# Residual add of the binary projection moved from GpSimd to the vector engine, for all of the first run and the last block of the second

A Trainium2 kernel in raw Bass, reviewed for correctness before it was run.

## The reference

~~~python
import numpy as np
import jax
import jax.numpy as jnp
def _softmax(x, axis=-1):
    return jax.nn.softmax(x, axis=axis)
def _gelu(x):
    return jax.nn.gelu(x, approximate=True)
def _silu(x):
    return jax.nn.silu(x)
def _sigmoid(x):
    return jax.nn.sigmoid(x)
def _layernorm(x, axis=-1, eps=1e-05):
    m = jnp.mean(x, axis=axis, keepdims=True)
    v = jnp.var(x, axis=axis, keepdims=True)
    return (x - m) / jnp.sqrt(v + eps)
def _scatter_add(tgt, idx, src, axis=0):
    return tgt.at[idx].add(src)
def _segment_sum(src, seg, n):
    return jax.ops.segment_sum(src, seg, n)
kernel_name = 'mk_macaron_d2_jaxref_r4_085720'
def setup_inputs(seed: int=0):
    np.random.seed(seed)
    _w = jnp.asarray
    def _L0_attn_setup():
        import jax, jax.numpy as jnp
        import numpy as np
        D_MODEL = 256
        NUM_HEADS = 16
        HEAD_DIM = D_MODEL // NUM_HEADS
        CHUNK = 64
        B, T = (4, 1024)
        def l2norm(x, eps=1e-06):
            return x * jax.lax.rsqrt(jnp.sum(x * x, axis=-1, keepdims=True) + eps)
        def _forward(x, Wq, Wk, Wv, Wg, Wo, Wb, Wa, dt_bias, A_log, norm_w):
            Bb, Tt, D = x.shape
            H, K, C = (NUM_HEADS, HEAD_DIM, CHUNK)
            n = Tt // C
            q = l2norm((x @ Wq).reshape(Bb, Tt, H, K)) / np.sqrt(K)
            k = l2norm((x @ Wk).reshape(Bb, Tt, H, K))
            v = (x @ Wv).reshape(Bb, Tt, H, K)
            gate = (x @ Wg).reshape(Bb, Tt, H, K)
            beta = jax.nn.sigmoid(x @ Wb)
            decay = -jnp.exp(A_log)[None, None, :] * jax.nn.softplus(x @ Wa + dt_bias)
            q = jnp.transpose(q, (0, 2, 1, 3)).astype(jnp.float32)
            k = jnp.transpose(k, (0, 2, 1, 3)).astype(jnp.float32)
            v = jnp.transpose(v, (0, 2, 1, 3)).astype(jnp.float32)
            beta_h = jnp.transpose(beta, (0, 2, 1))[..., None]
            v = v * beta_h
            k_beta = k * beta_h
            q = q.reshape(Bb, H, n, C, K)
            k = k.reshape(Bb, H, n, C, K)
            v = v.reshape(Bb, H, n, C, K)
            k_beta = k_beta.reshape(Bb, H, n, C, K)
            g = jnp.cumsum(jnp.transpose(decay, (0, 2, 1)).reshape(Bb, H, n, C), axis=-1)
            tril = jnp.tril(jnp.ones((C, C), bool))
            strict = jnp.tril(jnp.ones((C, C), bool), -1)
            diff = g[..., :, None] - g[..., None, :]
            L = jnp.where(tril, jnp.exp(jnp.where(tril, diff, 0.0)), 0.0)
            P = jnp.where(strict, jnp.einsum('bhncd,bhnmd->bhncm', k_beta, k) * L, 0.0)
            Ainv = jnp.eye(C, dtype=P.dtype) + P
            Pk = P
            for _ in range(int(np.ceil(np.log2(C))) - 1):
                Pk = Pk @ Pk
                Ainv = Ainv + Pk @ Ainv
            v = Ainv @ v
            k_cumdecay = Ainv @ (k_beta * jnp.exp(g)[..., None])
            def step(S, inp):
                q_i, k_i, v_i, kcd_i, g_i, L_i = inp
                attn = jnp.where(tril, jnp.einsum('bhck,bhmk->bhcm', q_i, k_i) * L_i, 0.0)
                v_new = v_i - kcd_i @ S
                o_i = q_i * jnp.exp(g_i)[..., None] @ S + attn @ v_new
                g_last = g_i[..., -1:]
                S_new = S * jnp.exp(g_last)[..., None] + jnp.einsum('bhck,bhcd->bhkd', k_i * jnp.exp(g_last - g_i)[..., None], v_new)
                return (S_new, o_i)
            to_scan = lambda a: jnp.moveaxis(a, 2, 0)
            S0 = jnp.zeros((Bb, H, K, K), jnp.float32)
            _, o = jax.lax.scan(step, S0, (to_scan(q), to_scan(k), to_scan(v), to_scan(k_cumdecay), to_scan(g), to_scan(L)))
            o = jnp.transpose(o, (1, 0, 3, 2, 4)).reshape(Bb, Tt, H, K)
            o = o * jax.lax.rsqrt(jnp.mean(o * o, axis=-1, keepdims=True) + 1e-05) * norm_w
            o = o * jax.nn.silu(gate)
            return o.reshape(Bb, Tt, D) @ Wo
        key = jax.random.key(seed)
        ks = jax.random.split(key, 10)
        s = 1.0 / np.sqrt(D_MODEL)
        inp = {'x': jax.random.normal(ks[0], (B, T, D_MODEL), jnp.float32), 'Wq': jax.random.normal(ks[1], (D_MODEL, D_MODEL), jnp.float32) * s, 'Wk': jax.random.normal(ks[2], (D_MODEL, D_MODEL), jnp.float32) * s, 'Wv': jax.random.normal(ks[3], (D_MODEL, D_MODEL), jnp.float32) * s, 'Wg': jax.random.normal(ks[4], (D_MODEL, D_MODEL), jnp.float32) * s, 'Wo': jax.random.normal(ks[5], (D_MODEL, D_MODEL), jnp.float32) * s, 'Wb': jax.random.normal(ks[6], (D_MODEL, NUM_HEADS), jnp.float32) * s, 'Wa': jax.random.normal(ks[7], (D_MODEL, NUM_HEADS), jnp.float32) * s, 'dt_bias': jnp.ones((NUM_HEADS,), jnp.float32), 'A_log': jnp.log(jax.random.uniform(ks[8], (NUM_HEADS,), jnp.float32, 0.001, 16.0)), 'norm_w': jnp.ones((HEAD_DIM,), jnp.float32)}
        return inp
    _L0_attn_in = _L0_attn_setup()
    def _L0_ffn_setup():
        import jax, jax.numpy as jnp
        import numpy as np
        DIM = 256
        HIDDEN = 768
        SCALE = 1.0 / 127.0
        def _dequant(w_int, dtype):
            return w_int.astype(dtype) * jnp.asarray(SCALE, dtype)
        key = jax.random.key(seed)
        k_x, k_g, k_u, k_d = jax.random.split(key, 4)
        x = jax.random.normal(k_x, (4, 512, DIM), dtype=jnp.float32)
        w_gate = jax.random.randint(k_g, (HIDDEN, DIM), -127, 128, dtype=jnp.int32)
        w_up = jax.random.randint(k_u, (HIDDEN, DIM), -127, 128, dtype=jnp.int32)
        w_down = jax.random.randint(k_d, (DIM, HIDDEN), -127, 128, dtype=jnp.int32)
        return {'x': x, 'w_gate': w_gate, 'w_up': w_up, 'w_down': w_down}
    _L0_ffn_in = _L0_ffn_setup()
    def _L1_attn_setup():
        import jax, jax.numpy as jnp
        import numpy as np
        B, L, D, N = (2, 2048, 256, 128)
        EPS = 1e-05
        key = jax.random.key(seed)
        ks = jax.random.split(key, 6)
        x = jax.random.normal(ks[0], (B, L, D), dtype=jnp.float32)
        Lambda_real = jax.random.normal(ks[1], (N,), dtype=jnp.float32)
        Lambda_imag = jax.random.normal(ks[2], (N,), dtype=jnp.float32)
        C_real = jax.random.normal(ks[3], (D, N), dtype=jnp.float32)
        C_imag = jax.random.normal(ks[4], (D, N), dtype=jnp.float32)
        param_D = jax.random.normal(ks[5], (D,), dtype=jnp.float32)
        gamma = jnp.ones((D,), dtype=jnp.float32)
        beta = jnp.zeros((D,), dtype=jnp.float32)
        return {'x': x, 'Lambda_real': Lambda_real, 'Lambda_imag': Lambda_imag, 'C_real': C_real, 'C_imag': C_imag, 'param_D': param_D, 'gamma': gamma, 'beta': beta}
    _L1_attn_in = _L1_attn_setup()
    def _L1_ffn_setup():
        import jax, jax.numpy as jnp
        import numpy as np
        MAX_VAL = 100.0
        key = jax.random.key(seed)
        k1, k2, k3 = jax.random.split(key, 3)
        B, S, D_IN, D_OUT = (4, 2048, 256, 256)
        x = jax.random.normal(k1, (B, S, D_IN), dtype=jnp.float32)
        weights = jax.random.normal(k2, (D_OUT, D_IN), dtype=jnp.float32)
        scale = jnp.ones((D_OUT,), dtype=jnp.float32)
        bias = jax.random.normal(k3, (D_OUT,), dtype=jnp.float32)
        return {'x': x, 'weights': weights, 'scale': scale, 'bias': bias}
    _L1_ffn_in = _L1_ffn_setup()
    _d = {'L0_attn_x': _L0_attn_in['x'], 'L0_attn_Wq': _L0_attn_in['Wq'], 'L0_attn_Wk': _L0_attn_in['Wk'], 'L0_attn_Wv': _L0_attn_in['Wv'], 'L0_attn_Wg': _L0_attn_in['Wg'], 'L0_attn_Wo': _L0_attn_in['Wo'], 'L0_attn_Wb': _L0_attn_in['Wb'], 'L0_attn_Wa': _L0_attn_in['Wa'], 'L0_attn_dt_bias': _L0_attn_in['dt_bias'], 'L0_attn_A_log': _L0_attn_in['A_log'], 'L0_attn_norm_w': _L0_attn_in['norm_w'], 'L0_ffn_w_gate': _L0_ffn_in['w_gate'], 'L0_ffn_w_up': _L0_ffn_in['w_up'], 'L0_ffn_w_down': _L0_ffn_in['w_down'], 'L1_attn_Lambda_real': _L1_attn_in['Lambda_real'], 'L1_attn_Lambda_imag': _L1_attn_in['Lambda_imag'], 'L1_attn_C_real': _L1_attn_in['C_real'], 'L1_attn_C_imag': _L1_attn_in['C_imag'], 'L1_attn_param_D': _L1_attn_in['param_D'], 'L1_attn_gamma': _L1_attn_in['gamma'], 'L1_attn_beta': _L1_attn_in['beta'], 'L1_ffn_weights': _L1_ffn_in['weights'], 'L1_ffn_scale': _L1_ffn_in['scale'], 'L1_ffn_bias': _L1_ffn_in['bias']}
    _x0 = _d['L0_attn_x']
    _d['L0_attn_x'] = jax.random.normal(jax.random.fold_in(jax.random.key(seed), 1), (2, 2048, 256), dtype=_x0.dtype)
    del _x0
    return _d
def reference(L0_attn_x, L0_attn_Wq, L0_attn_Wk, L0_attn_Wv, L0_attn_Wg, L0_attn_Wo, L0_attn_Wb, L0_attn_Wa, L0_attn_dt_bias, L0_attn_A_log, L0_attn_norm_w, L0_ffn_w_gate, L0_ffn_w_up, L0_ffn_w_down, L1_attn_Lambda_real, L1_attn_Lambda_imag, L1_attn_C_real, L1_attn_C_imag, L1_attn_param_D, L1_attn_gamma, L1_attn_beta, L1_ffn_weights, L1_ffn_scale, L1_ffn_bias):
    def _L0_attn_ref(x, Wq, Wk, Wv, Wg, Wo, Wb, Wa, dt_bias, A_log, norm_w):
        import jax, jax.numpy as jnp
        import numpy as np
        D_MODEL = 256
        NUM_HEADS = 16
        HEAD_DIM = D_MODEL // NUM_HEADS
        CHUNK = 64
        B, T = (4, 1024)
        def l2norm(x, eps=1e-06):
            return x * jax.lax.rsqrt(jnp.sum(x * x, axis=-1, keepdims=True) + eps)
        def _forward(x, Wq, Wk, Wv, Wg, Wo, Wb, Wa, dt_bias, A_log, norm_w):
            Bb, Tt, D = x.shape
            H, K, C = (NUM_HEADS, HEAD_DIM, CHUNK)
            n = Tt // C
            q = l2norm((x @ Wq).reshape(Bb, Tt, H, K)) / np.sqrt(K)
            k = l2norm((x @ Wk).reshape(Bb, Tt, H, K))
            v = (x @ Wv).reshape(Bb, Tt, H, K)
            gate = (x @ Wg).reshape(Bb, Tt, H, K)
            beta = jax.nn.sigmoid(x @ Wb)
            decay = -jnp.exp(A_log)[None, None, :] * jax.nn.softplus(x @ Wa + dt_bias)
            q = jnp.transpose(q, (0, 2, 1, 3)).astype(jnp.float32)
            k = jnp.transpose(k, (0, 2, 1, 3)).astype(jnp.float32)
            v = jnp.transpose(v, (0, 2, 1, 3)).astype(jnp.float32)
            beta_h = jnp.transpose(beta, (0, 2, 1))[..., None]
            v = v * beta_h
            k_beta = k * beta_h
            q = q.reshape(Bb, H, n, C, K)
            k = k.reshape(Bb, H, n, C, K)
            v = v.reshape(Bb, H, n, C, K)
            k_beta = k_beta.reshape(Bb, H, n, C, K)
            g = jnp.cumsum(jnp.transpose(decay, (0, 2, 1)).reshape(Bb, H, n, C), axis=-1)
            tril = jnp.tril(jnp.ones((C, C), bool))
            strict = jnp.tril(jnp.ones((C, C), bool), -1)
            diff = g[..., :, None] - g[..., None, :]
            L = jnp.where(tril, jnp.exp(jnp.where(tril, diff, 0.0)), 0.0)
            P = jnp.where(strict, jnp.einsum('bhncd,bhnmd->bhncm', k_beta, k) * L, 0.0)
            Ainv = jnp.eye(C, dtype=P.dtype) + P
            Pk = P
            for _ in range(int(np.ceil(np.log2(C))) - 1):
                Pk = Pk @ Pk
                Ainv = Ainv + Pk @ Ainv
            v = Ainv @ v
            k_cumdecay = Ainv @ (k_beta * jnp.exp(g)[..., None])
            def step(S, inp):
                q_i, k_i, v_i, kcd_i, g_i, L_i = inp
                attn = jnp.where(tril, jnp.einsum('bhck,bhmk->bhcm', q_i, k_i) * L_i, 0.0)
                v_new = v_i - kcd_i @ S
                o_i = q_i * jnp.exp(g_i)[..., None] @ S + attn @ v_new
                g_last = g_i[..., -1:]
                S_new = S * jnp.exp(g_last)[..., None] + jnp.einsum('bhck,bhcd->bhkd', k_i * jnp.exp(g_last - g_i)[..., None], v_new)
                return (S_new, o_i)
            to_scan = lambda a: jnp.moveaxis(a, 2, 0)
            S0 = jnp.zeros((Bb, H, K, K), jnp.float32)
            _, o = jax.lax.scan(step, S0, (to_scan(q), to_scan(k), to_scan(v), to_scan(k_cumdecay), to_scan(g), to_scan(L)))
            o = jnp.transpose(o, (1, 0, 3, 2, 4)).reshape(Bb, Tt, H, K)
            o = o * jax.lax.rsqrt(jnp.mean(o * o, axis=-1, keepdims=True) + 1e-05) * norm_w
            o = o * jax.nn.silu(gate)
            return o.reshape(Bb, Tt, D) @ Wo
        return _forward(x, Wq, Wk, Wv, Wg, Wo, Wb, Wa, dt_bias, A_log, norm_w)
    def _L0_ffn_ref(x, w_gate, w_up, w_down):
        import jax, jax.numpy as jnp
        import numpy as np
        DIM = 256
        HIDDEN = 768
        SCALE = 1.0 / 127.0
        def _dequant(w_int, dtype):
            return w_int.astype(dtype) * jnp.asarray(SCALE, dtype)
        wg = _dequant(w_gate, x.dtype)
        wu = _dequant(w_up, x.dtype)
        wd = _dequant(w_down, x.dtype)
        gate = jnp.einsum('bsd,hd->bsh', x, wg)
        up = jnp.einsum('bsd,hd->bsh', x, wu)
        h = jax.nn.silu(gate) * up
        return jnp.einsum('bsh,dh->bsd', h, wd)
    def _L1_attn_ref(x, Lambda_real, Lambda_imag, C_real, C_imag, param_D, gamma, beta):
        import jax, jax.numpy as jnp
        import numpy as np
        B, L, D, N = (2, 2048, 256, 128)
        EPS = 1e-05
        seq_len = x.shape[1]
        mean = jnp.mean(x, axis=-1, keepdims=True)
        var = jnp.mean(jnp.square(x - mean), axis=-1, keepdims=True)
        u = (x - mean) * jax.lax.rsqrt(var + EPS) * gamma + beta
        residual = u * param_D
        Lam = -jnp.exp(Lambda_real) + 1j * jnp.exp(Lambda_imag)
        C = (C_real + 1j * C_imag) * (jnp.exp(Lam) - 1.0) / Lam
        ar = jnp.arange(seq_len, dtype=jnp.float32)
        S = jnp.exp(Lam[:, None] * ar[None, :])
        K = jnp.einsum('hn,nl->lh', C, S).real
        n_fft = seq_len * 2
        u_f = jnp.fft.rfft(u, n=n_fft, axis=-2)
        K_f = jnp.fft.rfft(K, n=n_fft, axis=-2)
        y = jnp.fft.irfft(u_f * K_f, n=n_fft, axis=-2)[..., :seq_len, :]
        return y + residual
    def _L1_ffn_ref(x, weights, scale, bias):
        import jax, jax.numpy as jnp
        import numpy as np
        MAX_VAL = 100.0
        w = (weights >= 0.0).astype(x.dtype) * 2.0 - 1.0
        y = jnp.einsum('bsi,oi->bso', x, w)
        y = y * scale + bias
        y = jnp.clip(y, -MAX_VAL, MAX_VAL)
        return y
    x = L0_attn_x
    x = x + 0.5 * _L0_ffn_ref(_layernorm(x, axis=-1), L0_ffn_w_gate, L0_ffn_w_up, L0_ffn_w_down)
    x = x + _L0_attn_ref(_layernorm(x, axis=-1), L0_attn_Wq, L0_attn_Wk, L0_attn_Wv, L0_attn_Wg, L0_attn_Wo, L0_attn_Wb, L0_attn_Wa, L0_attn_dt_bias, L0_attn_A_log, L0_attn_norm_w)
    x = x + 0.5 * _L0_ffn_ref(_layernorm(x, axis=-1), L0_ffn_w_gate, L0_ffn_w_up, L0_ffn_w_down)
    x = x + 0.5 * _L1_ffn_ref(_layernorm(x, axis=-1), L1_ffn_weights, L1_ffn_scale, L1_ffn_bias)
    x = x + _L1_attn_ref(_layernorm(x, axis=-1), L1_attn_Lambda_real, L1_attn_Lambda_imag, L1_attn_C_real, L1_attn_C_imag, L1_attn_param_D, L1_attn_gamma, L1_attn_beta)
    x = x + 0.5 * _L1_ffn_ref(_layernorm(x, axis=-1), L1_ffn_weights, L1_ffn_scale, L1_ffn_bias)
    return x
_drawn_inputs = setup_inputs
def setup_inputs(seed=0):
    import zlib
    import numpy as np
    out = dict(_drawn_inputs(seed))
    spreads = {'L0_attn_dt_bias': (1.0, 0.2),
     'L0_attn_norm_w': (1.0, 0.2),
     'L1_attn_gamma': (1.0, 0.2),
     'L1_attn_beta': (0.0, 0.1),
     'L1_ffn_scale': (1.0, 0.2)}
    factors = {}
    for name, (base, spread) in spreads.items():
        noise = np.random.default_rng([zlib.crc32(name.encode()), seed]).standard_normal(out[name].shape)
        drawn = base * np.exp(spread * noise) if base else spread * noise
        out[name] = jnp.asarray(drawn.astype(out[name].dtype))
    for name, factor in factors.items():
        out[name] = (out[name] * factor).astype(out[name].dtype)
    return out
~~~

## The kernel before

This version passed the check below.

Parts that the change does not touch are left out, as marked.

~~~python
from contextlib import ExitStack
import concourse.bass as bass
from concourse import mybir
F32 = mybir.dt.float32
F32R = mybir.dt.float32r
I32 = mybir.dt.int32
ALU = mybir.AluOpType
ACT = mybir.ActivationFunctionType
AX_X = mybir.AxisListType.X
P = 128
DM = 256
KD = DM // P
HID = 768
MH = HID // P
NH, HD = 16, 16
G2 = NH * HD // P
BLK = 4
NT = 32
TB = 16
NBLK = NT // BLK
NG = NT * NH
CPG = 16
NLOAD = DM // CPG
TWO_PI_A = 6.28125
TWO_PI_B = 6.283185307179586 - 6.28125
N_CONST = 5 * P + 3 * 32 + 2 + 4 + P + 2
ROUND = 12582912.0
# ... lines 28 to 46 left out
def build(nc, io):
    ctx = ExitStack()
    with ctx:
        def sem(name):
            return ctx.enter_context(nc.semaphore(name))
        def sb(name, cols, dt=F32):
            return ctx.enter_context(nc.sbuf_tensor(name, [P, cols], dt))
        B = Box()
        B.io = io
        B.nc = nc
        B.psum = ctx.enter_context(nc.psum_tensor("psum", [P, 4096], F32))[:]
# ... lines 58 to 87 left out
        B.taps_dram = nc.dram_tensor("taps_scratch", (DM, 2 * P), F32, kind="Internal")
        B.P_dram = nc.dram_tensor("within_scratch", (NT, 65536), F32, kind="Internal")
        B.T_dram = nc.dram_tensor("inverse_scratch", (NT, 65536), F32, kind="Internal")
        B.xT_dram = nc.dram_tensor("turned_scratch", (KD, P * NT * P), F32, kind="Internal")
        B.g_dram = nc.dram_tensor("decay_scratch", (2, NT * NH * P), F32, kind="Internal")
        B.eg_dram = nc.dram_tensor("faded_scratch", (NT, NH * P), F32, kind="Internal")
        B.Kd_dram = nc.dram_tensor("key_scratch", (NT, P * DM), F32, kind="Internal")
        S = Box()
# ... lines 96 to 107 left out
        def phase_memory(kind, shape, within=None):
            mem = ExitStack()
            def take(name, cols):
                return mem.enter_context(nc.sbuf_tensor(f"{kind}_{name}", [P, cols], F32))[:]
            M = Box()
# ... lines 113 to 126 left out
        late = phase_memory("late", late_memory)
        B.X2, B.MV2, B.rows = made["late"].X2, made["late"].MV2, made["late"].rows
        B.rstd2, B.shift2, B.U, B.N2 = made["late"].rstd2, made["late"].shift2, made["late"].U, made["late"].N2
        phase_memory("binary", binary_memory).close()
# ... lines 131 to 220 left out
AHEAD = 3
def first_stats(v, own, B, S, run, b, j):
    if run == 0 and j == 0:
        v.wait_ge(S.x_in[b], 64)
    i = tile_stats(v, own, B, B.X, B.MV, BLK * b + j)
    if j == BLK - 1:
        i.then_inc(S.f_stats, 1)
def first_factors(g, own, B, S, run, b):
    if run == 0 or b >= AHEAD:
        g.wait_ge(S.f_stats, b + 1 if run == 0 else NBLK + b + 1 - AHEAD)
    row_factors(g, own, B, B.MV, BLK * b, BLK * b + BLK).then_inc(S.f_rstd, 1)
def row_factors(g, own, B, MV, t0, t1):
# ... lines 233 to 265 left out
def ffn_order(gate_up, rows, turn, down):
    rows(0)
    turn(0)
    for b in range(NBLK):
        for m in range(MH):
            gate_up(b, m)
            if m == 1:
                if b > 0:
                    down(b - 1)
                if b + 1 < NBLK:
                    rows(b + 1)
            if m == 3 and b + 1 < NBLK:
                turn(b + 1)
    down(NBLK - 1)
def nothing(b):
    pass
def ffn_tensor(pe, B, M, S, run):
    blocks = 0 if run == 0 else NBLK
    base, tiles = MH * blocks, BLK * blocks
    def turn(b):
        turn_block(pe, B, S, M.xn, b, blocks)
    def gate_up(b, m):
# ... lines 288 to 292 left out
        for w, bank, done in ((B.w_gate, B.bank[n % 2], S.gate_mm), (B.w_up, B.bank[2 + n % 2], S.up_mm)):
            if run == 0 and n == 0:
                pe.wait_ge(S.w_ready, 1 if w is B.w_gate else 2)
            if w is B.w_up and n >= 2:
                pe.wait_ge(S.hid, base + n - 1)
            for k in range(KD):
                for hl in range(2):
                    i = pe.matmul(bank[:], w[:, k * HID + m * P:k * HID + (m + 1) * P].bitcast(F32R), M.XT[b % 2][hl][k].bitcast(F32R),
                                  start=(k == 0 and hl == 0), stop=(k == 1 and hl == 1))
            i.then_inc(done, 1)
    def down(b):
        pe.wait_ge(S.hid_lo, base + MH * b + MH)
        if run == 0 and b == 0:
            pe.wait_ge(S.w_ready, 3)
        for j in range(BLK):
# ... lines 308 to 311 left out
            for m in range(MH):
                for hl in range(2):
                    i = pe.matmul(o, M.H[b % 2][hl][:, m * 512 + j * P:m * 512 + (j + 1) * P].bitcast(F32R),
                                  B.w_down[:, m * DM:(m + 1) * DM].bitcast(F32R), start=(m == 0 and hl == 0),
                                  stop=(m == MH - 1 and hl == 1))
            i.then_inc(S.out_mm, 1)
    ffn_order(gate_up, nothing, turn, down)
def ffn_scalar(a, own, B, M, S, run):
    blocks = 0 if run == 0 else NBLK
    base = MH * blocks
    def rows(b):
        if run == 1 and b == 0:
            return
        a.wait_ge(S.f_rstd, blocks + b + 1)
# ... lines 326 to 341 left out
    for b in range(2):
        a.wait_ge(S.f_new, blocks + b + 1)
        if run == 0:
# ... lines 345 to 347 left out
            block_rows(a, B, B.X, B.gates_xn[b], b).then_inc(S.a_xn, 1)
        else:
            block_rows(a, B, B.X, B.binary_xn[b], b).then_inc(S.b_xn, 1)
def ffn_vector(v, own, B, M, S, run):
    blocks = 0 if run == 0 else NBLK
    base, tiles = MH * blocks, BLK * blocks
    def turn(b):
# ... lines 355 to 358 left out
    def gate_up(b, m):
# ... lines 360 to 365 left out
        v.wait_ge(S.hid, base + n + 1)
        if b >= 2 and m == 0:
            v.wait_ge(S.out_mm, tiles + BLK * (b - 1))
        v.tensor_copy(M.H[b % 2][0][:, m * 512:(m + 1) * 512].bitcast(F32R), M.hid[n % 3]).then_inc(S.hid_hi, 1)
        if m >= 2 and b + AHEAD < NBLK:
            first_stats(v, own, B, S, run, b + AHEAD, m - 2)
        if run == 0 and n == MH * (NBLK - 2):
            v.wait_ge(S.raw_in[3], 16)
            own.seq(v.tensor_scalar(M.raw[3], M.raw[3], 0.0, 2.0, ALU.is_ge, ALU.mult))
# ... lines 375 to 381 left out
            v.wait_ge(S.x_new, tiles + t + 1)
            i = tile_stats(v, own, B, B.X, B.MV, t)
        i.then_inc(S.f_done, 1)
    ffn_order(gate_up, nothing, turn, down)
def ffn_gpsimd(g, own, B, M, S, run):
    blocks = 0 if run == 0 else NBLK
    base = MH * blocks
    def new_factors(b):
        g.wait_ge(S.f_done, blocks + b + 1)
        row_factors(g, own, B, B.MV, BLK * b, BLK * b + BLK).then_inc(S.f_new, 1)
    def gate_up(b, m):
        n = MH * b + m
        hi, lo = (M.H[b % 2][hl][:, m * 512:(m + 1) * 512] for hl in range(2))
        g.wait_ge(S.hid_hi, base + n + 1)
        g.tensor_tensor(lo.bitcast(F32R), M.hid[n % 3], hi, ALU.subtract).then_inc(S.hid_lo, 1)
        if m == 1 and b + 2 < NBLK:
            first_factors(g, own, B, S, run, b + 2)
        if m == MH - 1 and b > 0:
            new_factors(b - 1)
    ffn_order(gate_up, nothing, nothing, nothing)
    new_factors(NBLK - 1)
def scaled_rows(a, B, X, dst, t):
    return a.activation(dst, X[:, t, :], ACT.Identity, bias=B.shift[:, t:t + 1], scale=B.rstd[:, t:t + 1])
def block_rows(a, B, X, dst, b):
    for j in range(BLK):
        i = scaled_rows(a, B, X, dst[:, j * DM:(j + 1) * DM], BLK * b + j)
    return i
STATS_LAG, ROOT_LAG, ROWS_LAG, FLIP_LAG = 2, 3, 4, 5
FLIPPED = 2 * (NBLK - FLIP_LAG)
def two(ap):
    return ap.rearrange("p (q d) -> p q d", q=2)
def both_of(ap, k):
    return ap[:, k:NT:TB, :]
def moved_stats(v, own, B, S, b):
    v.wait_ge(S.late_in[b], 64 + 128)
    for t in (2 * b, 2 * b + 1, TB + 2 * b, TB + 2 * b + 1):
        i = tile_stats(v, own, B, B.X2, B.MV2, t)
    i.then_inc(S.m_stats, 1)
def moved_factors(g, own, B, S, b):
    mean, var = (B.MV2[:, :, i].rearrange("p (q t) -> p q t", q=2)[:, :, 2 * b:2 * b + 2] for i in range(2))
    rstd, shift, half = (x.rearrange("p (q t) -> p q t", q=2)[:, :, 2 * b:2 * b + 2] for x in (B.rstd2, B.shift2, B.minus_half[:]))
    g.wait_ge(S.m_stats, b + 1)
    g.tensor_scalar(shift, mean, -1.0, None, ALU.mult)
    own.seq(g.tensor_scalar(rstd, var, 1e-5, None, ALU.add))
    own.seq(g.tensor_tensor(rstd, rstd, half, ALU.pow))
    g.tensor_tensor(shift, shift, rstd, ALU.mult).then_inc(S.m_rstd, 1)
def input_rows(a, B, S, k):
    a.wait_ge(S.m_rstd, k // 2 + 1)
    if k >= 2:
        a.wait_ge(S.n_flip, k - 1)
    for q in range(2):
        t = q * TB + k
        i = a.activation(B.N2[k % 2][:, q * DM:(q + 1) * DM], B.X2[:, t, :], ACT.Identity, bias=B.shift2[:, t:t + 1], scale=B.rstd2[:, t:t + 1])
    i.then_inc(S.n_xn, 1)
def input_flip(pe, B, S, k):
    pe.wait_ge(S.n_xn, k + 1)
    if k >= 2:
        pe.wait_ge(S.n_gamma, k - 1)
    pe.matmul(B.bank[6 + k % 2][:], B.flip, B.N2[k % 2], start=True, stop=True).then_inc(S.n_flip, 1)
def input_strength(v, B, S, k):
    v.wait_ge(S.n_flip, k + 1)
    v.tensor_tensor(both_of(B.U, k), two(B.bank[6 + k % 2][:]), bcast_mid(B.rows[2], 2), ALU.mult).then_inc(S.n_gamma, 1)
def input_offset(v, B, S, k):
    u = both_of(B.U, k)
    v.wait_ge(S.n_gamma, k + 1)
    v.tensor_tensor(u, u, bcast_mid(B.rows[3], 2), ALU.add).then_inc(S.n_u, 1)
def binary_sems(S, sem):
    S.b_stats, S.b_rstd, S.m_stats, S.m_rstd = sem("b_stats"), sem("b_rstd"), sem("m_stats"), sem("m_rstd")
    S.b_xn, S.b_xt_ps, S.b_xt, S.b_mm = sem("b_xn"), sem("b_xt_ps"), sem("b_xt"), sem("b_mm")
    S.b_clip, S.b_x, S.b_weights, S.rows_in = sem("b_clip"), sem("b_x"), sem("b_weights"), sem("rows_in")
    S.late_in = S.x_in
def late_memory(M, take):
    M.X2 = take("X", NT * DM).rearrange("p (t d) -> p t d", t=NT)
    M.MV2 = take("mean_var", 2 * NT).rearrange("p (t two) -> p t two", two=2)
    M.rstd2, M.shift2 = take("rstd", NT), take("shift", NT)
    M.U = take("U", NT * DM).rearrange("p (t d) -> p t d", t=NT)
    M.N2 = [take(f"N2{i}", 2 * DM) for i in range(2)]
    M.rows = [take(f"{n}_row", DM) for n in ("scale", "bias", "gamma", "beta")]
def binary_memory(M, take):
    M.Y = [take(f"Y{i}", 2 * DM) for i in range(4)]
    M.xn = [take(f"xn{i}", BLK * DM) for i in range(2)]
    M.XT = [[take(f"XT{s}{k}", 512) for k in range(KD)] for s in range(3)]
def binary_tensor(pe, B, M, S, run):
    blocks, pairs = run * NBLK, run * NT // 2
    def turn(b):
        pe.wait_ge(S.b_xn, blocks + b + 1)
        for k in range(KD):
            if blocks + b > 0:
                pe.wait_ge(S.b_xt, 2 * (blocks + b - 1) + k + 1)
            for j in range(BLK):
                i = pe.transpose(B.bank[4 + k][:, j * P:(j + 1) * P], M.xn[b % 2][:, j * DM + k * P:j * DM + (k + 1) * P], B.ident)
            i.then_inc(S.b_xt_ps, 1)
    def project(b):
        pe.wait_ge(S.b_xt, 2 * (blocks + b) + 2)
        pe.wait_ge(S.b_weights, 1)
        for h in range(2):
            p = 2 * b + h
            if p >= 4:
                pe.wait_ge(S.b_clip, pairs + p - 3)
            o = B.bank[p % 4]
            for j in range(2):
                for k in range(KD):
                    i = pe.matmul(o[:, j * DM:(j + 1) * DM], M.XT[b % 3][k][:, (2 * h + j) * P:(2 * h + j + 1) * P],
                                  B.w_bin[:, k * DM:(k + 1) * DM], start=(k == 0), stop=(k == KD - 1))
            i.then_inc(S.b_mm, 1)
    turn(0)
    turn(1)
    for b in range(NBLK):
        if run == 0 and b >= FLIP_LAG:
            input_flip(pe, B, S, 2 * (b - FLIP_LAG))
            input_flip(pe, B, S, 2 * (b - FLIP_LAG) + 1)
        project(b)
        if b + 2 < NBLK:
            turn(b + 2)
def binary_scalar(a, own, B, M, S, run):
    blocks, pairs = run * NBLK, run * NT // 2
    X = B.X if run == 0 else B.X2
    def norm(b):
        if run == 1:
            a.wait_ge(S.b_rstd, b + 1)
        block_rows(a, B, X, M.xn[b % 2], b).then_inc(S.b_xn, 1)
    def keep(b):
        for k in range(KD):
            a.wait_ge(S.b_xt_ps, 2 * (blocks + b) + k + 1)
            if b >= 3:
                a.wait_ge(S.b_mm, pairs + 2 * (b - 2))
            a.activation(M.XT[b % 3][k], B.bank[4 + k][:], ACT.Copy).then_inc(S.b_xt, 1)
    if run == 1:
        norm(0)
        norm(1)
    for b in range(NBLK):
        keep(b)
        if b + 2 < NBLK:
            norm(b + 2)
        if run == 0 and b >= ROWS_LAG:
            input_rows(a, B, S, 2 * (b - ROWS_LAG))
            input_rows(a, B, S, 2 * (b - ROWS_LAG) + 1)
def binary_vector(v, own, B, M, S, run):
    pairs = run * NT // 2
    def stats(b):
        for t in range(BLK * b, BLK * b + BLK):
            i = tile_stats(v, own, B, B.X2, B.MV2, t)
        i.then_inc(S.b_stats, 1)
    def weights():
        scale_row, bias_row = B.rows[0], B.rows[1]
        v.wait_ge(S.rows_in, 64)
        for k in range(KD):
            w = B.w_bin[:, k * DM:(k + 1) * DM]
            i = v.scalar_tensor_tensor(out=w, in0=w, scalar=0.5, in1=scale_row, op0=ALU.mult, op1=ALU.mult)
        i.then_inc(S.b_weights, 1)
        own.seq(v.tensor_scalar(bias_row, bias_row, 0.5, None, ALU.mult))
    def clip(b):
        for p in (2 * b, 2 * b + 1):
            v.wait_ge(S.b_mm, pairs + p + 1)
            if p >= 4:
                v.wait_ge(S.b_x, pairs + p - 3)
            y = M.Y[p % 4]
            both = B.bank[p % 4].rearrange("p (j n) -> p j n", j=2)
            own.seq(v.tensor_tensor(y.rearrange("p (j n) -> p j n", j=2), both, bcast_mid(B.rows[1], 2), ALU.add))
            v.tensor_scalar(y, y, -50.0, 50.0, ALU.max, ALU.min).then_inc(S.b_clip, 1)
    if run == 0:
        weights()
    else:
        for b in range(3):
            stats(b)
    for b in range(NBLK):
        if run == 1 and b + 3 < NBLK:
            stats(b + 3)
        if run == 0 and b >= FLIP_LAG:
            input_strength(v, B, S, 2 * (b - FLIP_LAG))
            input_strength(v, B, S, 2 * (b - FLIP_LAG) + 1)
            input_offset(v, B, S, 2 * (b - FLIP_LAG))
            input_offset(v, B, S, 2 * (b - FLIP_LAG) + 1)
        clip(b)
        if run == 0 and b >= STATS_LAG:
            moved_stats(v, own, B, S, b - STATS_LAG)
def binary_gpsimd(g, own, B, M, S, run):
    X = B.X if run == 0 else B.X2
    pairs = run * NT // 2
    def factors(b):
        g.wait_ge(S.b_stats, b + 1)
        row_factors(g, own, B, B.MV2, BLK * b, BLK * b + BLK).then_inc(S.b_rstd, 1)
    if run == 1:
        for b in range(3):
            factors(b)
    for b in range(NBLK):
        if run == 1 and b + 3 < NBLK:
            factors(b + 3)
        if run == 0 and b >= ROOT_LAG:
            moved_factors(g, own, B, S, b - ROOT_LAG)
        for p in (2 * b, 2 * b + 1):
            g.wait_ge(S.b_clip, pairs + p + 1)
            x = X[:, 2 * p:2 * p + 2, :]
            g.tensor_tensor(x, M.Y[p % 4].rearrange("p (j n) -> p j n", j=2), x, ALU.add).then_inc(S.b_x, 1)
def binary_sync(e, B, M, S, run):
    pairs = run * NT // 2
    if run == 0:
        for r, name in zip(B.rows, ("scale", "bias", "gamma", "beta")):
            e.dma_start(r, all_rows(B.io[name], DM)).then_inc(S.rows_in, 16)
        for b in range(NBLK):
            e.wait_ge(S.b_x, pairs + 2 * (b + 1))
            for q in range(4):
                for odd in range(2):
                    t, to = (q % 2) * TB + 2 * b, 64 * odd + 32 * (q // 2)
                    src = B.X[32 * q:32 * q + 32, BLK * b + odd:BLK * b + BLK:2, :]
                    e.dma_start(B.X2[to:to + 32, t:t + 2, :], src).then_inc(S.late_in[b], 16)
        return
    out = B.io["out"].rearrange("(t p) d -> p t d", p=P)
    for b in range(NBLK):
        e.wait_ge(S.b_x, pairs + 2 * (b + 1))
        e.dma_start(out[:, BLK * b:BLK * b + BLK, :], B.X2[:, BLK * b:BLK * b + BLK, :]).then_inc(S.out, 16)
def taps_sems(S, sem):
    S.lam_in = sem("lam_in")
    S.lam_curves, S.lam_parts, S.lam_mm = sem("lam_curves"), sem("lam_parts"), sem("lam_mm")
    S.taps_ready, S.taps_out = sem("taps_ready"), sem("taps_out")
def taps_memory(M, take):
    M.lam, M.Craw, M.work = take("lam", 2), take("Craw", 2 * DM), take("work", 24)
    M.tmp, M.ctmp = take("tmp", 2 * P), take("ctmp", 2 * DM)
def taps_load(e, B, M, S):
    io = B.io
    e.dma_start(M.lam[:, 0:1], io["lam_re"].rearrange("(n a) -> n a", a=1)).then_inc(S.lam_in, 16)
    e.dma_start(M.lam[:, 1:2], io["lam_im"].rearrange("(n a) -> n a", a=1)).then_inc(S.lam_in, 16)
    e.dma_start(M.Craw[:, 0:DM], io["C_re"]).then_inc(S.lam_in, 16)
    e.dma_start(M.Craw[:, DM:], io["C_im"]).then_inc(S.lam_in, 16)
    e.dma_start(M.work[:, 16:18], io["param_D"]).then_inc(S.lam_in, 16)
def taps_store(e, B, M, S):
    e.wait_ge(S.taps_ready, KD)
    e.dma_start(B.taps_dram.ap().rearrange("(k p) n -> p k n", p=P), M.taps).then_inc(S.taps_out, 16)
def taps_exponents(a, own, M, S):
    a.wait_ge(S.lam_in, 80)
    own.seq(a.activation(M.work[:, 0:2], M.lam, ACT.Exp))
    a.activation(M.work[:, 2:3], M.work[:, 0:1], ACT.Exp, scale=-1.0).then_inc(S.lam_curves, 1)
def taps_sines(a, M, S):
    a.wait_ge(S.lam_parts, 1)
    a.activation(M.work[:, 5:6], M.work[:, 4:5], ACT.Sin)
    a.activation(M.work[:, 6:7], M.work[:, 4:5], ACT.Sin, scale=0.5).then_inc(S.lam_curves, 1)
def taps_keep_powers(a, B, S):
    a.wait_ge(S.lam_mm, 1)
    a.activation(B.into_re[:], B.bank[6][:, 0:P], ACT.Copy)
    a.activation(B.into_im[:], B.bank[6][:, P:2 * P], ACT.Copy)
def taps_turn_powers(pe, B, S):
    pe.wait_ge(S.lam_parts, 2)
    pe.transpose(B.bank[6][:, 0:P], B.pow_re[:, 0:P], B.ident)
    pe.transpose(B.bank[6][:, P:2 * P], B.pow_im[:, 0:P], B.ident).then_inc(S.lam_mm, 1)
def taps_products(pe, B, S):
    pe.wait_ge(S.lam_parts, 3)
    for k in range(KD):
        o = B.bank[7][:, k * P:(k + 1) * P]
        pe.matmul(o, B.C_re[:, k * P:(k + 1) * P], B.pow_re[:, 0:P], start=True, stop=False)
        i = pe.matmul(o, B.C_im[:, k * P:(k + 1) * P], B.neg_pow_im[:, 0:P], start=False, stop=True)
    i.then_inc(S.lam_mm, 1)
def taps_angle(v, own, B, M, S):
    seq = own.seq
    def col(k):
        return M.work[:, k:k + 1]
    v.wait_ge(S.lam_curves, 1)
    seq(v.tensor_scalar(col(3), col(1), 1.0 / (TWO_PI_A + TWO_PI_B), ROUND, ALU.mult, ALU.add))
    seq(v.tensor_scalar(col(3), col(3), -ROUND, None, ALU.add))
    seq(v.scalar_tensor_tensor(out=col(4), in0=col(3), scalar=-TWO_PI_A, in1=col(1), op0=ALU.mult, op1=ALU.add))
    seq(v.scalar_tensor_tensor(out=col(4), in0=col(3), scalar=-TWO_PI_B, in1=col(4), op0=ALU.mult, op1=ALU.add))
    v.tensor_scalar(col(4), col(4), 3.1415925, -3.1415925, ALU.min, ALU.max).then_inc(S.lam_parts, 1)
    v.memset(B.pow_re[:, 0:1], 1.0)
    v.memset(B.pow_im[:, 0:1], 0.0)
    v.memset(M.taps, 0.0)
def taps_double(v, own, B, M, first, end):
    seq, w = own.seq, first
    while w < end:
        R, I = B.pow_re[:, 1:1 + w], B.pow_im[:, 1:1 + w]
        br, bi = B.pow_re[:, w:w + 1], B.pow_im[:, w:w + 1]
        v.tensor_scalar(M.tmp[:, 0:w], I, bi, None, ALU.mult)
        seq(v.tensor_scalar(M.tmp[:, P:P + w], I, br, None, ALU.mult))
        v.scalar_tensor_tensor(out=B.pow_re[:, 1 + w:1 + 2 * w], in0=R, scalar=br, in1=M.tmp[:, 0:w], op0=ALU.mult, op1=ALU.subtract)
        seq(v.scalar_tensor_tensor(out=B.pow_im[:, 1 + w:1 + 2 * w], in0=R, scalar=bi, in1=M.tmp[:, P:P + w], op0=ALU.mult, op1=ALU.add))
        w *= 2
def taps_first_powers(v, own, B, M, S):
    seq = own.seq
    def col(k):
        return M.work[:, k:k + 1]
    v.wait_ge(S.lam_curves, 2)
    seq(v.tensor_tensor(col(7), col(6), col(6), ALU.mult))
    seq(v.tensor_scalar(col(7), col(7), -2.0, 1.0, ALU.mult, ALU.add))
    v.tensor_tensor(B.pow_re[:, 1:2], col(7), col(2), ALU.mult)
    seq(v.tensor_tensor(B.pow_im[:, 1:2], col(5), col(2), ALU.mult))
    taps_double(v, own, B, M, 1, 16)
def taps_last_powers(v, own, B, M, S):
    taps_double(v, own, B, M, 16, P)
    own.seq(v.tensor_scalar(B.step_im_neg[:], B.pow_im[:, P:P + 1], -1.0, None, ALU.mult))
    v.tensor_scalar(B.neg_pow_im[:], B.pow_im[:], -1.0, None, ALU.mult).then_inc(S.lam_parts, 1)
    v.tensor_scalar(B.step_diag[:], B.ident, B.pow_im[:, P:P + 1], None, ALU.mult)
    v.tensor_scalar(B.step_diag_neg[:], B.ident, B.step_im_neg[:], None, ALU.mult)
def taps_weights(v, own, B, M, S):
    seq = own.seq
    def col(k):
        return M.work[:, k:k + 1]
    seq(v.tensor_scalar(col(8), B.pow_re[:, 1:2], -1.0, None, ALU.add))
    v.tensor_tensor(col(9), col(0), col(0), ALU.mult)
    seq(v.tensor_tensor(col(10), col(1), col(1), ALU.mult))
    seq(v.tensor_tensor(col(9), col(9), col(10), ALU.add))
    seq(v.reciprocal(col(9), col(9)))
    v.tensor_tensor(col(11), B.pow_im[:, 1:2], col(1), ALU.mult)
    seq(v.tensor_tensor(col(12), col(8), col(0), ALU.mult))
    seq(v.tensor_tensor(col(13), col(11), col(12), ALU.subtract))
    seq(v.tensor_tensor(col(13), col(13), col(9), ALU.mult))
    v.tensor_tensor(col(11), B.pow_im[:, 1:2], col(0), ALU.mult)
    seq(v.tensor_tensor(col(12), col(8), col(1), ALU.mult))
    seq(v.tensor_tensor(col(14), col(11), col(12), ALU.add))
    seq(v.tensor_tensor(col(14), col(14), col(9), ALU.mult))
    seq(v.tensor_scalar(col(14), col(14), -1.0, None, ALU.mult))
    v.tensor_scalar(M.ctmp[:, 0:DM], M.Craw[:, DM:], col(14), None, ALU.mult)
    seq(v.tensor_scalar(M.ctmp[:, DM:], M.Craw[:, DM:], col(13), None, ALU.mult))
    seq(v.scalar_tensor_tensor(out=B.C_re[:], in0=M.Craw[:, 0:DM], scalar=col(13), in1=M.ctmp[:, 0:DM], op0=ALU.mult, op1=ALU.subtract))
    v.scalar_tensor_tensor(out=B.C_im[:], in0=M.Craw[:, 0:DM], scalar=col(14), in1=M.ctmp[:, DM:], op0=ALU.mult, op1=ALU.add).then_inc(S.lam_parts, 1)
def taps_keep(v, own, B, M, S):
    v.wait_ge(S.lam_in, 80)
    for k in range(KD):
        v.wait_ge(S.lam_mm, 2)
        own.seq(v.tensor_copy(M.taps[:, k, P:2 * P], B.bank[7][:, k * P:(k + 1) * P]))
        v.tensor_tensor(M.taps[:, k, P:P + 1], M.taps[:, k, P:P + 1], M.work[:, 16 + k:17 + k], ALU.add).then_inc(S.taps_ready, 1)
QKVG = 4 * DM
SUB = 32
def gates_sems(S, sem):
    S.w_in, S.vec_in = sem("d_w_in"), sem("d_vec_in")
    S.a_xn, S.a_xn2, S.a_xt_ps, S.a_xt = sem("a_xn"), sem("a_xn2"), sem("a_xt_ps"), sem("a_xt")
    S.a_logit, S.a_rows, S.a_turned = sem("a_logit"), sem("a_rows"), sem("a_turned")
    S.a_neg, S.a_exp1, S.a_plus = sem("a_neg"), sem("a_exp1"), sem("a_plus")
    S.a_g, S.a_parts, S.a_faded = sem("a_g"), sem("a_parts"), sem("a_faded")
    S.a_g_ps, S.a_nb_ps, S.a_g_rows = sem("a_g_ps"), sem("a_nb_ps"), sem("a_g_rows")
    S.xt_out, S.g_out = [sem("xt_out0"), sem("xt_out1")], sem("g_out")
    S.a_ln, S.a_decay, S.a_cum, S.a_sum = sem("a_ln"), sem("a_decay"), sem("a_cum"), sem("a_sum")
    S.a_sums, S.a_last = sem("a_sums"), sem("a_last")
def shared_memory(M, take):
    M.w_in = take("w_in", KD * (QKVG + 2 * NH)).rearrange("p (k n) -> p k n", k=KD)
    M.w_out = take("w_out", KD * DM)
    M.nb = [take(f"nb{i}", NG) for i in range(2)]
    M.eg, M.bekd = take("eg", NG), take("bekd", NG)
    M.egl = take("egl", NT * 8)
    M.G = [take(f"G{i}", NH * SUB) for i in range(2)]
def gates_memory(M, take):
    M.xn = [take(f"xn{i}", BLK * DM) for i in range(2)]
    M.g_hiT, M.g_loT, M.egT = (take(n, NG) for n in ("g_hiT", "g_loT", "egT"))
    M.taps = take("taps", KD * 2 * P).rearrange("p (k n) -> p k n", k=KD)
    M.vec = take("vec", 2 * NH + 1)
    M.dt_row, M.A_row, M.nw_col = M.vec[:, 0:NH], M.vec[:, NH:2 * NH], M.vec[:, 2 * NH:]
    M.hexp = take("hexp", G2 * P)
    M.sums = take("sums", P)
    M.XT = [[take(f"XT{i}{k}", 512) for k in range(KD)] for i in range(2)]
    M.rows = [take(f"rows{i}", 512) for i in range(2)]
    M.wk = [take(f"wk{i}", 2 * NG) for i in range(2)]
    M.adec, M.g_sb, M.lnb, M.nb_sum = (take(n, NG) for n in ("adec", "g_sb", "lnb", "nb_sum"))
    M.g_hi, M.g_lo = (take(n, NG) for n in ("g_hi", "g_lo"))
    taps_memory(M, take)
# ... lines 733 to 923 left out
LAG_FORM, LAG_PAD, LAG_APPLY, LAG_SCAN, LAG_OUT = 1, 5, 6, 7, 8
SLOTS = NT + LAG_OUT
HALF_SOLVE = 29
SOLVE_AHEAD = 10
# ... lines 928 to 975 left out
def solve_step(k):
    return 1 if k == 0 else (k - 1) // 2 + 2
def at(stage, t, *more):
    if 0 <= t < NT:
# ... lines 980 to 985 left out
def inverse_in(e, B, M, S, t, blocks, done):
    e.wait_ge(S.i_back[t // 2 % 2], 16 * (t // 4 + 1))
    if t < 2:
        e.wait_ge(S.zero, 1)
    else:
        e.wait_ge(S.u_mm, t - 1)
    for q in blocks:
        src = bass.AP(tensor=B.T_dram, offset=t * 65536 + q * 1024, ap=[[SUB, SUB], [4096, NH], [1, SUB]])
        e.dma_start(blocks_of(M.T[t % 2], q), src).then_inc(done[t % 2], 16)
def delta_sync(e, B, M, S, run):
# ... lines 996 to 1041 left out
    for n in range(SLOTS):
# ... lines 1043 to 1045 left out
        at(keys_in, n - 2)
        if n % 2 and 0 <= (n - 5) // 2 < NT // 2:
            pair_back((n - 5) // 2)
        if 0 <= n - 5 < NT:
            inverse_in(e, B, M, S, n - 5, (0, 1), S.i_diag)
        at(within_out, n - LAG_FORM)
        if n % 2 == 0 and 0 <= (n - 2) // 2 < NT // 2:
            pair_in((n - 2) // 2)
def delta_tensor(pe, B, M, S, run):
# ... lines 1055 to 1113 left out
    def from_values(t, half):
# ... lines 1115 to 1118 left out
        for s in range(2):
            q = 2 * half + s
            for g in range(G2):
                for r in range(4):
                    rows = slice(SUB * r, SUB * r + SUB)
                    pe.matmul(bank[6][rows, (2 * q + g) * SUB:(2 * q + g + 1) * SUB], M.UT[rows, g * P + SUB * q:g * P + SUB * q + SUB],
                              B.ident[rows, SUB * r:SUB * r + SUB], start=(s == 0 and g == 0), stop=False, skip_group_check=True)
    def from_state(t, half):
        if half == 0:
            pe.wait_ge(S.u_w, 2 * t + 2)
            if t == 0:
                pe.wait_ge(S.zero, 1)
            else:
                pe.wait_ge(S.s_x, 2 * t)
        else:
            pe.wait_ge(S.s_x, 2 * t + 1)
        X = M.S0[t % 2] if half == 0 else M.X1
        for s in range(2):
            q = 2 * half + s
            for g in range(G2):
                for r in range(4):
                    rows = slice(SUB * r, SUB * r + SUB)
                    i = pe.matmul(bank[6][rows, (2 * q + g) * SUB:(2 * q + g + 1) * SUB], M.WT[rows, g * P + SUB * q:g * P + SUB * q + SUB],
                                  X[rows, (2 * s + g) * SUB:(2 * s + g + 1) * SUB], start=False, stop=(s == 1 and g == 1), skip_group_check=True)
        i.then_inc(S.s_ws, 1)
    def to_state(t, half):
# ... lines 1145 to 1156 left out
    def outputs(t):
        if t + LAG_SCAN < NT:
            pe.wait_ge(S.p_gate, t + LAG_SCAN + 1)
        else:
            pe.wait_ge(S.o_sq, t)
            pe.wait_ge(S.o_sb, t)
        pe.wait_ge(S.s_y, 2 * t + 2)
        for g in range(G2):
            for e in range(2):
                for q in range(4):
                    at_n = ((2 * g + e) * 4 + q) * SUB
                    o = bank[5][SUB * q:SUB * q + SUB, g * P:(g + 1) * P].rearrange("p (r e d) -> p e r d", e=2, d=HD)[:, e]
                    y = M.y[t % 2][:, q * DM + g * P + e * 64:q * DM + g * P + (e + 1) * 64].rearrange("p (r d) -> p r d", d=HD)
                    pe.matmul(o, M.AT[t % 6][:, at_n:at_n + SUB], y, start=(g == 0 and e == 0), stop=False, skip_group_check=True)
        pe.wait_ge(S.s_wide, 2 * t + 2)
        for g in range(G2):
            for q in range(4):
                X = M.wide[q // 2]
# ... lines 1175 to 1189 left out
    for n in range(SLOTS):
        Z = n - LAG_SCAN
# ... lines 1192 to 1206 left out
def delta_scalar(a, own, B, M, S, run):
# ... lines 1208 to 1252 left out
    def spread_vk(t):
        if t == 0:
            a.wait_ge(S.zero, 1)
        else:
            a.wait_ge(S.u_mm, t)
        a.wait_ge(S.p_v, t + 1)
# ... lines 1259 to 1275 left out
    def keep_y(t, half):
        a.wait_ge(S.s_ws, 2 * t + half + 1)
        if t < 2:
            a.wait_ge(S.zero, 1)
        else:
            a.wait_ge(S.s_o, t - 1)
        for r in range(4):
# ... lines 1283 to 1286 left out
    def widen(t, half):
        if half == 1:
            a.wait_ge(S.s_1, t + 1)
        elif t > 0:
            a.wait_ge(S.s_x, 2 * t)
        else:
            a.wait_ge(S.zero, 1)
        if t > 0:
            a.wait_ge(S.s_o, t)
        X = M.S1 if half else M.S0[t % 2]
# ... lines 1297 to 1314 left out
    for n in range(SLOTS):
        Z = n - LAG_SCAN
# ... lines 1317 to 1338 left out
def delta_vector(v, own, B, M, S, run):
# ... lines 1340 to 1381 left out
    def solve(n, first, end):
        for turn in range(first, end):
# ... lines 1384 to 1386 left out
            R = M.PR[m % 2]
# ... lines 1388 to 1394 left out
            j = solve_step(k)
            second = k > 0 and k % 2 == 0
            n_after = SUB - 1 - j
            after = R3[:, 0:j, j + 1:]
            if j <= 2:
                c = 1 if second else 0
                v.wait_ge(S.i_step, solve_count(m, j - 1))
                i = v.scalar_tensor_tensor(out=R3[:, c, j + 1:], in0=R3[:, j, j + 1:], scalar=R3[:, c, j:j + 1], in1=R3[:, c, j + 1:],
                                           op0=ALU.mult, op1=ALU.add)
            elif n_after <= 2:
                c = SUB - 1 if second else j + 1
                v.wait_ge(S.i_step, solve_count(m, 2 * j - 3))
                i = v.scalar_tensor_tensor(out=R3[:, 0:j, c], in0=R3[:, 0:j, j], scalar=R3[:, j, c:c + 1], in1=R3[:, 0:j, c],
                                           op0=ALU.mult, op1=ALU.add)
            else:
                t3 = M.tmp[:, 0:j * n_after].rearrange("p (c i) -> p c i", c=j)
                v.wait_ge(S.i_step, solve_count(m, k))
                if second:
                    i = v.tensor_tensor(after, after, t3, ALU.add)
                else:
                    column, row = R3[:, 0:j, j:j + 1], R3[:, j:j + 1, j + 1:]
                    i = v.tensor_tensor(t3, column.to_broadcast([P, j, n_after]), row.to_broadcast([P, j, n_after]), ALU.mult)
# ... lines 1417 to 1422 left out
    def new_state(t, half):
        v.wait_ge(S.s_bm, 2 * t + half + 1)
        if half == 0:
# ... lines 1426 to 1428 left out
            v.tensor_tensor(M.X1, M.E0, M.Bm, ALU.subtract).then_inc(S.s_x, 1)
        else:
            v.wait_ge(S.s_e, 2 * t + 2)
            if t > 0:
# ... lines 1433 to 1449 left out
    for n in range(SLOTS):
        Z, O = n - LAG_SCAN, n - LAG_OUT
# ... lines 1452 to 1477 left out
def delta_gpsimd(g, own, B, M, S, run):
# ... lines 1479 to 1522 left out
    for n in range(SLOTS):
        Z = n - LAG_SCAN
# ... lines 1525 to 1532 left out
FIRST_TAPS = 4
PLACES = 4 * (TB - FIRST_TAPS)
RING = 8
# ... lines 1536 to 1539 left out
def taps_of(B, M, i):
    r = i % RING
    return M.T[r] if r < 4 else B.X_sb[:, (r - 4) * CPG * P:(r - 3) * CPG * P]
def taps_count(i):
    return 64 + 128 + 16 * (i // RING + 1)
# ... lines 1545 to 1567 left out
def space_tensor(pe, B, M, S, run):
    bank = B.bank
    def product(i):
        if i == 0:
            pe.wait_ge(S.n_u, TB)
        else:
            pe.wait_ge(S.h_rows, i)
        pe.wait_ge(S.late_in[i % RING], taps_count(i))
# ... lines 1576 to 1589 left out
    def taps(k, part):
        for m in range(2 * NLOAD):
            if place(m) == 4 * (k - FIRST_TAPS) + part:
                if m % 2 == 0:
                    product(m // 2)
                else:
                    turn(m // 2)
    def into(k):
# ... lines 1598 to 1623 left out
    for k in range(TB):
# ... lines 1625 to 1628 left out
        if k + 1 < TB - 1:
            into(k + 1)
        else:
            taps(k, 0)
            taps(k, 1)
# ... lines 1634 to 1643 left out
def space_vector(v, own, B, M, S, run):
# ... lines 1645 to 1670 left out
    def add_within(i):
        xv = B.X2[:, :, i * CPG:(i + 1) * CPG]
        v.wait_ge(S.h_turn, i + 1)
        v.wait_ge(S.n_u, TB)
        v.tensor_tensor(xv, bank[5 + 2 * (i % 2)][:].rearrange("p (c t) -> p t c", t=NT), xv, ALU.add).then_inc(S.h_x, 1)
        v.wait_ge(S.h_x, i + 1)
    def add_between(k):
        x = both_of(B.X2, k)
        v.wait_ge(S.st_y, k)
        v.tensor_tensor(x, two(bank[4][:]), x, ALU.add).then_inc(S.st_x, 1)
# ... lines 1681 to 1717 left out
_RENAMED = {"w_gate": "L0_ffn_w_gate", "w_up": "L0_ffn_w_up", "w_down": "L0_ffn_w_down", "w_bin": "L1_ffn_weights",
# ... lines 1719 to 1723 left out
_TRANSPOSED = ("w_gate", "w_up", "w_down", "w_bin", "C_re", "C_im")
def kernel(_launch=None, **inputs):
# ... lines 1726 to 1730 left out
    B, L, D = x.shape
    arrays = {"x": np.ascontiguousarray(x.reshape(B * L, D)), "consts": constants(), "hexp": head_rows()}
    for name, full in _RENAMED.items():
# ... lines 1734 to 1736 left out
        if name == "norm_w":
            a = np.tile(a, P // HD).reshape(P, 1)
        arrays[name] = np.ascontiguousarray(a.T if name in _TRANSPOSED else a)
    io = {n: nc.dram_tensor(f"in_{n}", a.shape, mybir.dt.from_np(a.dtype), kind="ExternalInput").ap()
          for n, a in arrays.items()}
    io["out"] = nc.dram_tensor("out", (B * L, D), F32, kind="ExternalOutput").ap()
# ... lines 1743 to 1749 left out
~~~

## The change

The binary feed-forward phase adds the clipped projection `M.Y` to the residual stream on GpSimd. This version gives the vector engine an `add_x(b)` that does the same add straight after `clip(b)`: for every block of run 0, and for the final block of run 1, where GpSimd's slower two-input add lies on the tail of the kernel. GpSimd keeps the adds of run 1's first seven blocks, so it still works in parallel while the vector engine does statistics and clipping. The semaphore `b_x` keeps its meaning of one count per finished pair of tiles.

~~~diff
--- before.py
+++ after.py
@@ -538,8 +538,14 @@
             y = M.Y[p % 4]
             both = B.bank[p % 4].rearrange("p (j n) -> p j n", j=2)
             own.seq(v.tensor_tensor(y.rearrange("p (j n) -> p j n", j=2), both, bcast_mid(B.rows[1], 2), ALU.add))
             v.tensor_scalar(y, y, -50.0, 50.0, ALU.max, ALU.min).then_inc(S.b_clip, 1)
+    def add_x(b):
+        X = B.X if run == 0 else B.X2
+        for p in (2 * b, 2 * b + 1):
+            v.wait_ge(S.b_clip, pairs + p + 1)
+            x = X[:, 2 * p:2 * p + 2, :]
+            v.tensor_tensor(x, M.Y[p % 4].rearrange("p (j n) -> p j n", j=2), x, ALU.add).then_inc(S.b_x, 1)
     if run == 0:
         weights()
     else:
         for b in range(3):
@@ -552,8 +558,10 @@
             input_strength(v, B, S, 2 * (b - FLIP_LAG) + 1)
             input_offset(v, B, S, 2 * (b - FLIP_LAG))
             input_offset(v, B, S, 2 * (b - FLIP_LAG) + 1)
         clip(b)
+        if run == 0 or b == NBLK - 1:
+            add_x(b)
         if run == 0 and b >= STATS_LAG:
             moved_stats(v, own, B, S, b - STATS_LAG)
 def binary_gpsimd(g, own, B, M, S, run):
     X = B.X if run == 0 else B.X2
@@ -568,9 +576,9 @@
         if run == 1 and b + 3 < NBLK:
             factors(b + 3)
         if run == 0 and b >= ROOT_LAG:
             moved_factors(g, own, B, S, b - ROOT_LAG)
-        for p in (2 * b, 2 * b + 1):
+        for p in (2 * b, 2 * b + 1) if run == 1 and b < NBLK - 1 else ():
             g.wait_ge(S.b_clip, pairs + p + 1)
             x = X[:, 2 * p:2 * p + 2, :]
             g.tensor_tensor(x, M.Y[p % 4].rearrange("p (j n) -> p j n", j=2), x, ALU.add).then_inc(S.b_x, 1)
 def binary_sync(e, B, M, S, run):
~~~

## The check

The check is the build for the chip, then a run in the instruction-level simulator with its race detector on. The run must end, and the outputs must be finite and agree with the reference within bounds. The ways it can end:

A. it passes
B. a data race: two accesses to the same memory (SBUF, PSUM or DRAM) that nothing orders, a PSUM bank conflict among them
C. a semaphore race: a wait that different increments can meet, or an increment or clear that is not ordered with a wait and can change what the wait sees
D. deadlock or hang: instructions wait on each other for ever, whether the build finds the cycle, the simulator stops, or the run times out
E. NaN or inf turns up in an output or on the way
F. wrong values: finite, but they differ from the reference by more than the check allows
G. a read of memory that was never written or still holds another tile's data, or an access out of bounds
H. the build refuses the kernel: no space, an operand or instruction that the hardware rules do not allow, or a check of the builder such as low-precision accumulation
I. the chip stops the program with an error

## The review, before the run

**Counts of `b_x`.** In run 0, `add_x` runs for b = 0..7 and gives 16 increments, all from the vector engine. In run 1 (`pairs` = 16), GpSimd gives 14 (pairs 0..13, values 17..30) and the vector engine gives 2 (pairs 14 and 15). The total is 32, as before, so no wait starves.

**Run 0.** The `b_x` increments come from one engine in program order. Sync's `e.wait_ge(S.b_x, pairs + 2 * (b + 1))` therefore still means that pairs up to 2b+1 are finished. The clip's `v.wait_ge(S.b_x, pairs + p - 3)` asks for the vector engine's own add of pair p-4, issued two blocks earlier. `moved_stats(b - STATS_LAG)` waits for copies gated only on adds already issued. No cycle is found.

**Run 0 into run 1.** GpSimd's first add of run 1 waits for `b_clip` 17. That lies behind the vector engine's run 0 adds, the copies and the space phase. The two producers are ordered at this border.

**Y buffers.** `add_x` waits `v.wait_ge(S.b_clip, pairs + p + 1)`, so the same-engine read after write of `M.Y[p % 4]` is ordered. Reuse in run 1 is safe up to p = 15, whose wait is 28. Before the vector engine adds anything in this run, only GpSimd can supply 17..28, so the value means pairs 0..11 are done.

**X and X2.** ACT's reads in `norm(b)` precede the add through `b_xn`, the PE, `b_xt` and `b_mm`, which `clip` waits for. The vector engine's earlier writes to X2 reach the same point through the statistics chain.

**Shapes and hardware rules.** The operands are the former ones: [128, 2, 256] fp32, all starting at partition 0 in SBUF. There is no quadrant mismatch, and PSUM is not involved in the add. Numerics do not change.

**End of run 1: two producers of one counter.** This place deserves the least trust. On the vector engine, `clip(7)` does p = 14 after `b_x` >= 27 and p = 15 after `b_x` >= 28. It then calls `add_x(7)`, whose only wait is on `b_clip`, the vector engine's own semaphore. So it is known only that GpSimd finished pairs 0..11.

GpSimd's adds of pairs 12 and 13 wait for `b_clip` 29 and 30. After that, nothing orders them against the vector engine's adds of pairs 14 and 15. The increments 29..32 can arrive as 12, 13, 14, 15, or as 12, 14, 13, 15, or as 14, 15, 12, 13.

Sync waits for block 6 with 16 + 2·7 = 30, and then stores `B.X2[:, BLK * b:BLK * b + BLK, :]`, tiles 24..27, which are pairs 12 and 13. From 28, the value 30 can be met by {12, 13}, {12, 14} or {14, 15}. In the last two cases the DMA reads X2 tiles that GpSimd has not finished writing. Before the change GpSimd alone produced the count, so 30 could only mean pairs 0..13.

The Trainium skill's page "Trainium Architecture — The Big Picture" says that engines run in parallel and synchronize only through semaphores. Likely timing does not close this: GpSimd probably finishes pair 13 before the vector engine ends two more clips and an add, but no line enforces it. Block 7's wait for 32 is sound, because it is the full total.

In a lucky simulated order the values would be right, so wrong output is unlikely to come first. A race detector that examines which increments can satisfy a wait should object to `b_x` at 30. The unordered X2 access is the consequence of the same fault. A cure would be a separate semaphore for the vector engine's last pairs, or a vector wait for `b_x` >= 30 before `add_x(7)`.

Chances: A 10%, B 9%, C 76%, D 2%, E 0.5%, F 1%, G 0.5%, H 0.5%, I 0.5%.

Forecast: C

## The result

The version failed with a semaphore race.

~~~text
SemaphoreRace: DVE (I-19365) increments semaphore 144:b_x from 30 to 31 and is not ordered after SP (I-21687)'s wait for it >= 30, which can be met by Pool (I-20489) (incremented it to 29), Pool (I-20491) (incremented it to 30) and also by Pool (I-20489) (incremented it to 29) and this update: on hardware the wait may pass after either.
~~~

## The repair

A later version passed the same check. Against the failing version:

~~~diff
--- before.py
+++ after.py
@@ -535,18 +535,20 @@
             v.wait_ge(S.b_mm, pairs + p + 1)
             if p >= 4:
                 v.wait_ge(S.b_x, pairs + p - 3)
             y = M.Y[p % 4]
             both = B.bank[p % 4].rearrange("p (j n) -> p j n", j=2)
             own.seq(v.tensor_tensor(y.rearrange("p (j n) -> p j n", j=2), both, bcast_mid(B.rows[1], 2), ALU.add))
             v.tensor_scalar(y, y, -50.0, 50.0, ALU.max, ALU.min).then_inc(S.b_clip, 1)
     def add_x(b):
         X = B.X if run == 0 else B.X2
+        if run == 1:
+            v.wait_ge(S.b_x, pairs + 2 * b)
         for p in (2 * b, 2 * b + 1):
             v.wait_ge(S.b_clip, pairs + p + 1)
             x = X[:, 2 * p:2 * p + 2, :]
             v.tensor_tensor(x, M.Y[p % 4].rearrange("p (j n) -> p j n", j=2), x, ALU.add).then_inc(S.b_x, 1)
     if run == 0:
         weights()
     else:
         for b in range(3):
             stats(b)
~~~

## Why

**The fault.** After the change, two engines that are not ordered with each other count into `b_x` at the end of run 1.

- The condition `if run == 1 and b < NBLK - 1` leaves GpSimd (Pool in the message) the adds of blocks 0..6, which are pairs 0..13.
- The condition `if run == 0 or b == NBLK - 1:` gives the vector engine (DVE) block 7, which is pairs 14 and 15.

Run 0 leaves `b_x` at 16, so `pairs` is 16 in run 1. GpSimd's fourteen increments should bring it from 17 to 30, and the vector engine's two to 31 and 32.

**The wait.** `binary_sync` stores block b after `e.wait_ge(S.b_x, pairs + 2 * (b + 1))`. For b = 6 that is 16 + 14 = 30, and it is meant to say that pairs 12 and 13 are finished.

**What orders the last four adds.**

1. In `clip(7)` the vector engine waits for `b_x` at 27 (p = 14) and 28 (p = 15). The value 28 covers pairs 0..11.
2. `add_x(7)` then waits only for `b_clip` at 31 and 32, which the vector engine itself raised.
3. GpSimd's adds of pairs 12 and 13 wait for `b_clip` at 29 and 30, which `clip(6)` gave.

From 28 on, GpSimd's two increments and the vector engine's two can therefore land in any mixture that keeps each engine's own order. The value 30 may mean {12, 13}, {12, 14} or {14, 15}.

**The message, counted out.** The Pool update to 29 is pair 12, the Pool update to 30 is pair 13, and the DVE update from 30 to 31 is pair 14. The simulated order was the intended one. The checker objects because the wait for 30 could also be met by pair 12 and pair 14, "this update". The old kernel had GpSimd as the only producer, so 30 had one meaning.

**The repair.** It adds two lines at the head of `add_x`: `if run == 1:` and `v.wait_ge(S.b_x, pairs + 2 * b)`. In run 1 `add_x` is called only with b = 7, so the wait is for 30. No vector increment of that run precedes this wait, so only GpSimd can bring the count to 30. The increments of pairs 14 and 15 then come after those of pairs 12 and 13, and the store's wait for 30 can again be met in only one way.

This is a cure and not a silencing, because it orders the increments themselves. It also keeps the adds of pairs 14 and 15 behind the adds whose result the store of block 6 reads.

The new wait cannot block for ever. GpSimd's adds of pairs 12 and 13 need `b_clip` 29 and 30, both raised in `clip(6)`, which stands before `clip(7)` and `add_x(7)` in the vector engine's code.

Every line of the repair serves this purpose. The run 0 adds on the vector engine are unchanged in the version that passed. They have a single producer, so they were not the cause. The wait for 32 before the last store was sound already, because 32 is the full count.

**Not settled.** The message names one alternative order. Whether {14, 15} could come first in practice is not shown, nor is the time margin between pair 13 on GpSimd and pair 14 on the vector engine.

## On a chip

It could do harm: if pair 14's increment lands before pair 13's add is done, the store of block 6 may read tiles 26 and 27 of `X2` without their last residual add, and the output would then be wrong, with nothing in the kernel to report it. This rests on the code and on the Trainium skill's page "Trainium Architecture — The Big Picture", which says that engines run in parallel and are synchronized only through semaphores. How often it would happen is not shown; in the simulated run the Pool increments came first.

## The review in hindsight

The review was right in letter, place and number. What decided it was asking which increments could make up 30 after 28, rather than stopping at the correct total: "From 28, the value 30 can be met by {12, 13}, {12, 14} or {14, 15}." The tool named the second of these. The review also did not let likely timing close the matter, and the message bears this out, since the run itself took the intended order and was still refused.

One of its two proposed cures, "a vector wait for `b_x` >= 30 before `add_x(7)`", is what the repair does. The other, a separate semaphore, was not run. It was also stated incompletely: `b_x` would then stop at 30, so the last store, which waits for `b_x` at 32, would have to wait for the new semaphore instead.

## What to carry to other kernels

When part of a loop's work moves to another engine but keeps counting into the same semaphore, a correct total is not enough. For every wait below the total, list which increments can be outstanding at that moment and whether a different set of them reaches the same value. If so, the wait has lost its single meaning. The passing version restores it by making the second producer wait for the first one's last count of that run before its own first increment of that run; this can be met here because the first producer needs nothing that the second does after that wait, which has to be checked in each kernel. A run that happens to take the intended order does not show that the wait has one meaning.
